# A change to a kernel

A Trainium2 kernel in Tile. Each change is traced through the code before it is run; then its result is given, and at the end why.

## The inputs

The reference program's inputs, by name, type and shape:

~~~text
x: float32 [4, 512, 256]
ctx_1024: float32 [4, 512, 256]
L0_xattn_Wq: float32 [256, 32]
L0_xattn_bq: float32 [32]
L0_xattn_Wk: float32 [256, 32]
L0_xattn_bk: float32 [32]
L0_xattn_Wv: float32 [256, 32]
L0_xattn_bv: float32 [32]
L0_xattn_Wo: float32 [32, 256]
L0_xattn_bo: float32 [256]
L0_ffn_ln_gamma: float32 [256]
L0_ffn_ln_beta: float32 [256]
L0_ffn_Wr: float32 [8, 256]
L0_ffn_W12: float32 [8, 2048, 256]
L0_ffn_W3: float32 [8, 256, 1024]
L1_xattn_Wq: float32 [256, 256]
L1_xattn_bq: float32 [256]
L1_xattn_Wkv: float32 [256, 512]
L1_xattn_bkv: float32 [512]
L1_xattn_Wout: float32 [256, 256]
L1_xattn_bout: float32 [256]
L1_ffn_gate_w: float32 [15, 256]
L1_ffn_fc1_w: float32 [15, 512, 256]
L1_ffn_fc1_b: float32 [15, 512]
L1_ffn_geglu_mult: float32 [15, 256]
L1_ffn_fc2_w: float32 [15, 256, 256]
L1_ffn_fc2_b: float32 [15, 256]
L1_ffn_s_fc1_w: float32 [1024, 256]
L1_ffn_s_fc1_b: float32 [1024]
L1_ffn_s_geglu_mult: float32 [512]
L1_ffn_s_fc2_w: float32 [256, 512]
L1_ffn_s_fc2_b: float32 [256]
~~~

## The kernel

This version passes the check below. Parts that the changes do not touch are left out, as marked.

~~~python
import math
from contextlib import ExitStack
import numpy as np
import concourse.bass as bass
import concourse.tile as tile
from concourse import mybir
from concourse.masks import make_identity, make_upper_triangular
from concourse._compat import with_exitstack
F32 = mybir.dt.float32
I32 = mybir.dt.int32
AF = mybir.ActivationFunctionType
ALU = mybir.AluOpType
AX = mybir.AxisListType
ENG = mybir.EngineType
PSUM = bass.MemoryType.PSUM
DRAM = bass.MemoryType.DRAM
P = 128
B, S, D = 4, 512, 256
T = B * S
NT = T // P
TB = S // P
DC = D // P
EPS = 1e-5
ATTN = {
# ... lines 25 to 27 left out
E0, K0, F0 = 8, 2, 1024
CAP = max(1, math.ceil(math.ceil(T * K0 * 1.25) / E0))
CT = CAP // P
SLOTS = E0 * CAP
CLAMP = 10000.0
E1, K1, F1 = 15, 3, 256
E1S = E1 + 2
FC = F1 // P
PAIR = 2 * P
NPAIR = (T * K1 + E1 * (PAIR - 1)) // PAIR
ROW = D + 2
WROW = DC * 2 * F1 + 2 * FC
@with_exitstack
def decoder_kernel(ctx: ExitStack, tc: tile.TileContext, a: dict, out: bass.AP):
    nc = tc.nc
    const = ctx.enter_context(tc.tile_pool(name="const", bufs=1))
    small = ctx.enter_context(tc.tile_pool(name="small", bufs=4))
    dram = ctx.enter_context(tc.tile_pool(name="dram", bufs=1, space=DRAM))
    def after(ins, earlier, reason):
        for e in earlier:
            tc.add_manual_dep(
                ins, e.name,
                mybir.DependencyInfo(mybir.DependencyClass.Sync, mybir.DependencyReason.DATA),
                reason=reason,
            )
    x = [const.tile([P, TB, D], F32, name=f"x{b}") for b in range(B)]
    ctxT = [const.tile([P, DC, S], F32, name=f"ctxT{b}") for b in range(B)]
    def load(name, eng=None, pool=const, tag=None):
        src = a[name]
        t = pool.tile(list(src.shape), F32, name=tag or name, tag=tag or name)
        (eng or nc.sync).dma_start(t, src)
        return t
    def load_row(name, eng=None):
        src = a[name]
        t = const.tile([P, src.shape[1]], F32, name=name)
        (eng or nc.sync).dma_start(t, src.to_broadcast([P, src.shape[1]]))
        return t
    aw = {}
    def load_attention(L, names):
        for n in names:
            aw[L, n] = (load_row if n in ("bv", "bo") else load)(f"{n}{L}")
    nc.sync.dma_start(x[0], a["x"][0])
    load_attention(0, ("Wq", "bq", "mask", "bo"))
    nc.sync.dma_start(ctxT[0], a["ctxT"][0])
    load_attention(0, ("Wk", "bk", "Wv", "bv", "Wo"))
    for b in range(1, B):
        nc.sync.dma_start(x[b], a["x"][b])
        inputs = nc.sync.dma_start(ctxT[b], a["ctxT"][b]).ins
    load_attention(1, ("Wq", "Wk", "Wv", "bq", "bk", "mask", "bv", "Wo", "bo"))
    gamma, beta = load_row("gamma"), load_row("beta")
    wr0 = load("WrT0")
    mult1 = load("mult1")
    ident = const.tile([P, P], F32, name="ident")
    make_identity(nc, ident)
    upper = const.tile([P, P], F32, name="upper")
    make_upper_triangular(nc, upper, 1.0, diag=False)
    ones = const.tile([P, P], F32, name="ones")
    nc.gpsimd.memset(ones, 1.0)
    iota0 = const.tile([P, NT, E0], F32, name="iota0")
    nc.gpsimd.iota(iota0, pattern=[[0, NT], [1, E0]], base=0, channel_multiplier=0, allow_small_or_imprecise_dtypes=True)
    steps1 = const.tile([P, E1, T // PAIR], F32, name="steps1")
    nc.gpsimd.iota(steps1, pattern=[[0, E1], [PAIR, T // PAIR]], base=0, channel_multiplier=0, allow_small_or_imprecise_dtypes=True)
    earlier1 = const.tile([P, E1, E1], F32, name="earlier1")
# ... lines 91 to 93 left out
        base=0, pattern=[[1, E1], [-1, E1]], channel_multiplier=0,
    )
    pairno = const.tile([P, NPAIR, E1], F32, name="pairno")
    nc.gpsimd.iota(pairno, pattern=[[1, NPAIR], [0, E1]], base=0, channel_multiplier=0, allow_small_or_imprecise_dtypes=True)
    token1 = const.tile([P, NT, K1], I32, name="token1")
    nc.gpsimd.iota(token1, pattern=[[P, NT], [T, K1]], base=0, channel_multiplier=1)
    iota1 = const.tile([P, NT, E1], F32, name="iota1")
    nc.gpsimd.iota(iota1, pattern=[[0, NT], [1, E1]], base=0, channel_multiplier=0, allow_small_or_imprecise_dtypes=True)
    spare = const.tile([P, K0, NT], F32, name="spare")
    nc.gpsimd.iota(spare, pattern=[[T, K0], [P, NT]], base=SLOTS, channel_multiplier=1, allow_small_or_imprecise_dtypes=True)
    slots = dram.tile([SLOTS + K0 * T, D], F32, name="slots")
    yslots = dram.tile([SLOTS, D], F32, name="yslots")
    xs = dram.tile([NPAIR * PAIR, ROW], F32, name="xs")
    y1 = dram.tile([K1 * T + NPAIR * PAIR, D], F32, name="y1")
    w2s = dram.tile([E1S, P, FC * D], F32, name="w2s")
    early = ExitStack()
    w0p = early.enter_context(tc.tile_pool(name="w0p", bufs=2))
    def load_w0(e):
        w12 = w0p.tile([P, DC, 2 * F0], F32, name="w12", tag="w12")
        w3 = w0p.tile([P, F0 // P, D], F32, name="w3", tag="w3")
        nc.sync.dma_start(w12, a["W12T"][e])
        nc.sync.dma_start(w3, a["W3T"][e])
        return w12, w3
    EB = 4
    filling = ExitStack()
    zp = filling.enter_context(tc.tile_pool(name="fill", bufs=1))
    zero = zp.tile([P, 8 * D], F32, name="zero")
    nc.gpsimd.memset(zero, 0.0)
    behind = zp.tile([P, NPAIR * 2], I32, name="behind")
    nc.gpsimd.iota(behind, pattern=[[P, NPAIR * 2]], base=K1 * T, channel_multiplier=1)
    empties = []
    for i in range(2):
        empty = zp.tile([P, EB, ROW], F32, name=f"empty{i}")
        nc.gpsimd.memset(empty, 0.0)
        empties.append(empty)
    step = 8 * P
    zeros, zeros1 = [], []
    for r in range(0, SLOTS, step):
        zeros.append(
            nc.scalar.dma_start(slots[r : r + step, :].rearrange("(p k) d -> p (k d)", p=P), zero).ins
        )
        after(zeros[-1], [inputs], "loads first")
    for r in range(0, NPAIR * PAIR, EB * P):
        empty = empties[r // (EB * P) % 2]
        nc.gpsimd.tensor_copy(
            empty[:, :, D : D + 1], behind[:, r // P : r // P + EB].unsqueeze(2).bitcast(F32)
        )
        zeros1.append(
            nc.scalar.dma_start(xs[r : r + EB * P, :].rearrange("(n p) d -> p n d", p=P), empty).ins
        )
        after(zeros1[-1], [inputs], "loads first")
    def layer_norm(o, i):
        n = i.shape[1]
        mv = small.tile([P, n, 2], F32, name="mv", tag="mv")
        for k in range(n):
            st = small.tile([P, 6], F32, name="st", tag="st")
            nc.vector.bn_stats(st, i[:, k, :])
            nc.vector.bn_aggr(mv[:, k, :], st)
        ve = small.tile([P, n], F32, name="ve", tag="ve")
        nc.vector.tensor_scalar(ve, mv[:, :, 1], EPS, None, ALU.add)
        sd = small.tile([P, n], F32, name="sd", tag="sd")
        nc.scalar.activation(sd, ve, AF.Sqrt)
        r = small.tile([P, n], F32, name="r", tag="r")
        nc.vector.reciprocal(r, sd)
        t = small.tile([P, n], F32, name="t", tag="t")
        nc.vector.tensor_tensor(t, ve, r, ALU.mult)
        nc.vector.tensor_tensor(t, t, r, ALU.mult)
        nc.vector.tensor_scalar(t, t, -0.5, 1.5, ALU.mult, ALU.add)
        rs = small.tile([P, n], F32, name="rs", tag="rs")
        nc.vector.tensor_tensor(rs, r, t, ALU.mult)
        for k in range(n):
            nc.vector.tensor_scalar(
                o[:, k, :], i[:, k, :], mv[:, k, 0:1], rs[:, k : k + 1], ALU.subtract, ALU.mult
            )
    def transpose_batch(psp, o, i, tag="misc"):
        for c in range(DC):
            pt = psp.tile([P, S], F32, name="pt", tag=tag)
            for k in range(TB):
                nc.tensor.transpose(pt[:, k * P : (k + 1) * P], i[:, k, c * P : (c + 1) * P], ident)
            if c % 2 == 0:
                nc.vector.tensor_copy(o[:, c, :], pt)
            else:
                nc.scalar.copy(o[:, c, :], pt)
    def over(t, n):
        return t.unsqueeze(2).to_broadcast([P, NT, n])
    def softmax(pool, logits, n, eps=0.0):
        m = pool.tile([P, NT], F32, name="sm_max")
        nc.vector.tensor_reduce(m, logits, AX.X, ALU.max)
        pr = pool.tile([P, NT, n], F32, name="sm_probs")
        nc.vector.tensor_tensor(pr, logits, over(m, n), ALU.subtract)
        nc.scalar.activation(pr, pr, AF.Exp)
        s = pool.tile([P, NT], F32, name="sm_sum")
# ... lines 186 to 191 left out
    def largest(pool, probs, iota, n, k):
        left = pool.tile([P, NT, n], F32, name="left")
        nc.vector.tensor_copy(left, probs)
        top, chosen, index = [], [], []
        for i in range(k):
            m = pool.tile([P, NT], F32, name=f"top{i}")
            nc.vector.tensor_reduce(m, left, AX.X, ALU.max)
            at = pool.tile([P, NT, n], F32, name=f"at{i}")
            nc.vector.tensor_tensor(at, left, over(m, n), ALU.is_equal)
            nc.vector.scalar_tensor_tensor(at, at, -float(n), iota, ALU.mult, ALU.add)
            ix = pool.tile([P, NT], F32, name=f"ix{i}")
            nc.vector.tensor_reduce(ix, at, AX.X, ALU.min)
            ch = pool.tile([P, NT, n], F32, name=f"ch{i}")
# ... lines 205 to 212 left out
    LEAD = 11
    def attention(L):
        p = ATTN[L]
        H, HD, G, STEP, HELP = p["H"], p["HD"], p["G"], p["STEP"], p["HELP"]
        W = {n: aw[L, n] for n in ("Wq", "Wk", "Wv", "Wo", "bq", "bk", "bv", "bo", "mask")}
        shared = L == 0
        VR = HD + 1
        pools = ExitStack()
        ap = pools.enter_context(tc.tile_pool(name=f"at{L}", bufs=2))
        wp = pools.enter_context(tc.tile_pool(name=f"atw{L}", bufs=3))
        ps_sc = pools.enter_context(tc.tile_pool(name=f"ps_sc{L}", bufs=3, space=PSUM))
        ps_av = pools.enter_context(tc.tile_pool(name=f"ps_av{L}", bufs=1, space=PSUM))
        ps_m = pools.enter_context(tc.tile_pool(name=f"ps_m{L}", bufs=1, space=PSUM))
        negmax = []
        for s in range(2):
            t = ap.tile([P, TB, P], F32, name=f"negmax{s}", bufs=1)
            nc.gpsimd.memset(t, 0.0)
            negmax.append(t)
        vs = []
        for i in range(2):
            v = ap.tile([P, TB, H * 32], F32, name=f"v{i}", bufs=1)
            nc.gpsimd.memset(v, 0.0)
            r = v.rearrange("p t (h i) -> p (t h) i", i=32)
            if shared:
                r = v.rearrange("p t (h i) -> p (t h) i", i=64)
                for s in range(2):
                    at = s * (32 + VR) + HD
                    nc.gpsimd.memset(r[:, :, at : at + 1], 1.0)
            else:
                nc.gpsimd.memset(r[:, :, HD : HD + 1], 1.0)
            vs.append(v)
        xnT, q, k, qa, av, o, oT = {}, {}, {}, {}, {}, {}, {}
        def normalize(b):
            xn = ap.tile([P, TB, D], F32, name="xn", tag="xn", bufs=1)
            layer_norm(xn, x[b])
            nc.gpsimd.tensor_tensor(x[b], x[b], W["bo"].unsqueeze(1).to_broadcast([P, TB, D]), ALU.add)
            xnT[b] = (xn, ap.tile([P, DC, S], F32, name="xnT", tag="xnT"))
        def turn(b, c):
            xn, t = xnT[b]
            pt = ps_m.tile([P, S], F32, name="pt", tag="misc")
            for i in range(TB):
                nc.tensor.transpose(pt[:, i * P : (i + 1) * P], xn[:, i, c * P : (c + 1) * P], ident)
            (nc.vector.tensor_copy if c == 0 else nc.scalar.copy)(t[:, c, :], pt)
        def values(b, half):
            v = vs[b % 2]
            kts = range(TB) if shared else range(2 * half, 2 * half + 2)
            n = H * HD
            pv = ps_m.tile([P, len(kts), n], F32, name="pv", tag="misc")
# ... lines 261 to 284 left out
        def project(b, g, n):
            rhs = xnT[b][1] if n == "q" else ctxT[b]
            pp = ps_m.tile([P, S], F32, name="pp", tag="misc")
# ... lines 288 to 292 left out
            for s in range(2):
# ... lines 294 to 296 left out
                t = wp.tile([P, S], F32, name=n + "T", tag=n + "T", bufs=4)
                one = n == "k" and shared
                nc.scalar.activation(
                    t, pp, AF.Identity, bias=W["b" + n][:, 2 * g + s : 2 * g + s + 1],
                    scale=1.0 if one else W["mask"][:, s : s + 1],
                )
                (q if n == "q" else k)[b, g, s] = t
        def maximum(u, i):
            b, g, s = u
            qt, jj = divmod(i, 2)
            sc = ps_sc.tile([P, 2, S], F32, name="sc", tag="sc")
            for j2 in range(2):
                j = 2 * jj + j2
                nc.tensor.matmul(
                    sc[:, j2, :], q[u][32 * j : 32 * j + 32, qt * P : (qt + 1) * P],
                    k[u][32 * j : 32 * j + 32, :], start=True, stop=True,
                )
            heads = negmax[s].rearrange("p t (j i) -> p t j i", i=32)
            nc.vector.tensor_reduce(
                heads[:, qt, 2 * jj : 2 * jj + 2, HELP[s]], sc, AX.X, ALU.max, negate=True
            )
        def helper(u):
            b, g, s = u
            pt = ps_m.tile([P, S], F32, name="ptm", tag="misc")
            for qt in range(TB):
                nc.tensor.transpose(pt[:, qt * P : (qt + 1) * P], negmax[s][:, qt, :], ident)
            t = wp.tile([P, S], F32, name="qa", tag="qa", bufs=2)
            nc.vector.tensor_tensor(t, pt, q.pop(u), ALU.add)
            qa[u] = t
        es = {}
        def exponential(u, i):
            kt, jj = divmod(i, 2)
            sc = ps_sc.tile([P, 2, S], F32, name="sct", tag="sc")
            for j2 in range(2):
                j = 2 * jj + j2
                nc.tensor.matmul(
                    sc[:, j2, :], k[u][32 * j : 32 * j + 32, kt * P : (kt + 1) * P],
                    qa[u][32 * j : 32 * j + 32, :], start=True, stop=True,
                )
            t = wp.tile([P, 2, S], F32, name="es", tag="es", bufs=6)
            nc.scalar.activation(t, sc, AF.Exp, scale=p["scale"])
            es[u, kt, jj] = t
        def weigh(u, kt):
            b, g, s = u
            first, last = (s == 0, s == 1) if shared else (True, True)
            if kt == 0 and first:
                av[b, g] = ps_av.tile([P, S], F32, name="av", tag="av")
            for j in range(4):
                h = 32 * (8 * g + 2 * j + s)
                nc.tensor.matmul(
                    av[b, g][32 * j : 32 * j + 32, :], vs[b % 2][:, kt, h : h + 32],
                    es[u, kt, j // 2][:, j % 2, :],
                    start=(first and kt == 0), stop=(last and kt == TB - 1),
                )
        def divide(u):
            b, g, s = u
            avs = wp.tile([P, S], F32, name="avs", tag="avs", bufs=2)
            nc.scalar.copy(avs, av[b, g])
            def rest():
                pa = ps_m.tile([P, TB, P], F32, name="pa", tag="misc")
                for qt in range(TB):
                    nc.tensor.transpose(pa[:, qt, :], avs[:, qt * P : (qt + 1) * P], ident)
                n = 2 if shared else 1
                r = pa.rearrange("p t (j i) -> p (t j) i", i=32)[:, :, : n * VR]
                r = r.rearrange("p m (s i) -> p m s i", i=VR)
                rec = small.tile([P, TB * 4, n], F32, name="rec", tag="rec")
                nc.vector.reciprocal(rec, r[:, :, :, HD])
                if (b not in o):
                    o[b] = ap.tile([P, TB, H * HD], F32, name="o", tag="o")
                if shared:
                    nc.vector.tensor_tensor(
                        o[b].rearrange("p t (j s i) -> p (t j) s i", s=2, i=HD), r[:, :, :, :HD],
                        rec.unsqueeze(3).to_broadcast([P, TB * 4, 2, HD]), ALU.mult,
                    )
                else:
                    nc.vector.tensor_tensor(
                        o[b].rearrange("p t (g j s i) -> p t g j s i", g=G, s=2, i=HD)[:, :, g, :, s, :],
                        pa.rearrange("p t (j i) -> p t j i", i=32)[:, :, :, :HD],
                        rec.rearrange("p (t j) s -> p t (j s)", t=TB).unsqueeze(3).to_broadcast([P, TB, 4, HD]),
                        ALU.mult,
                    )
            return rest
        KO = min(P, H * HD)
        def turn_back(b, c):
            pt = ps_m.tile([P, S], F32, name="po_t", tag="misc")
            for qt in range(TB):
                nc.tensor.transpose(pt[:KO, qt * P : (qt + 1) * P], o[b][:, qt, c * KO : (c + 1) * KO], ident)
            if c == 0:
                oT[b] = ap.tile([P, G, S], F32, name="oT", tag="oT")
            nc.scalar.copy(oT[b][:KO, c, :], pt[:KO, :])
        def output(b, half):
            po = ps_m.tile([P, 2, D], F32, name="po", tag="misc")
            for i in range(2):
                qt = 2 * half + i
                for c in range(G):
                    nc.tensor.matmul(
                        po[:, i, :], oT[b][:KO, c, qt * P : (qt + 1) * P], W["Wo"][:KO, c, :],
                        start=(c == 0), stop=(c == G - 1),
                    )
            xs = x[b][:, 2 * half : 2 * half + 2, :]
            nc.vector.tensor_tensor(xs, po, xs, ALU.add)
        units = [(b, g, s) for b in range(B) for g in range(G) for s in range(2)]
        N = len(units)
        U = 2 * G
        others = []
        for b in range(B):
            at = 8 * U * b - LEAD
            others.append((at - 9, lambda b=b: normalize(b)))
            for c in range(DC):
                others.append((at - 6 + c, lambda b=b, c=c: turn(b, c)))
            for g in range(G):
                at = 8 * (U * b + 2 * g) - LEAD
                for i, n in enumerate("kq"):
                    others.append((at - 4 + i, lambda b=b, g=g, n=n: project(b, g, n)))
            at = 8 * U * b
            for half in range(1 if shared else 2):
                others.append((at - 3 + half, lambda b=b, half=half: values(b, half)))
            end = 8 * U * (b + 1)
            for c in range(G):
# ... lines 416 to 419 left out
        for n, u in enumerate(units):
            others.append((8 * n - 2, lambda u=u: helper(u)))
            if not shared or u[2] == 1:
                others.append((8 * n + 11, lambda u=u: rest.pop(u)()))
        steps = {}
        busy = set()
        for at, f in sorted(others, key=lambda x: x[0]):
            while at in busy:
                at += 1
            busy.add(at)
            steps[at] = f
        first, last = min(steps), max(max(steps), 8 * N + 12)
        with tc.manual_schedule(engines={ENG.PE, ENG.DVE, ENG.Activation}):
            for t in range(first, last + 1):
                n, i = divmod(t + LEAD, 8)
                if 0 <= n < N:
                    maximum(units[n], i)
                n, i = divmod(t, 8)
                if 0 <= n < N:
                    exponential(units[n], i)
                n, i = divmod(t - 3, 8)
                if 0 <= n < N and i % 2 == 0:
                    u = units[n]
                    weigh(u, i // 2)
                    if i == 6 and (not shared or u[2] == 1):
                        rest[u] = divide(u)
                if t in steps:
                    steps[t]()
        pools.close()
    attention(0)
    filling.close()
    with tc.tile_pool(name="m0", bufs=1) as mp:
        xn2 = mp.tile([P, NT, D], F32, name="xn2")
        logits = mp.tile([P, NT, E0], F32, name="logits")
        with tc.tile_pool(name="m0r", bufs=2) as mr, tc.tile_pool(
            name="ps_r", bufs=2, space=PSUM
        ) as ps_r, tc.tile_pool(name="ps_l", bufs=1, space=PSUM) as ps_l:
            lg = ps_l.tile([P, NT, E0], F32, name="lg")
            for b in range(B):
                xa = mr.tile([P, TB, D], F32, name="xa", tag="xa")
                layer_norm(xa, x[b])
                xb = xn2[:, b * TB : (b + 1) * TB, :]
                layer_norm(xb, xa)
                nc.gpsimd.tensor_tensor(xb, xb, gamma.unsqueeze(1).to_broadcast([P, TB, D]), ALU.mult)
                nc.gpsimd.tensor_tensor(xb, xb, beta.unsqueeze(1).to_broadcast([P, TB, D]), ALU.add)
                xbT = mr.tile([P, DC, S], F32, name="xbT", tag="xbT")
                transpose_batch(ps_r, xbT, xb)
                for k in range(TB):
                    for c in range(DC):
                        nc.tensor.matmul(
                            lg[:, b * TB + k, :], xbT[:, c, k * P : (k + 1) * P], wr0[:, c, :],
                            start=(c == 0), stop=(c == DC - 1),
                        )
            nc.vector.tensor_scalar(logits, lg, -CLAMP, CLAMP, ALU.max, ALU.min)
            def rt(name, shape=(NT, E0)):
                return mp.tile([P, *shape], F32, name=name)
            probs = softmax(mp, logits, E0, 1e-12)
            top, chosen, index = largest(mp, probs, iota0, E0, K0)
            both = rt("both")
            nc.vector.tensor_tensor(both, chosen[0], chosen[1], ALU.add)
            flat = both.rearrange("p t e -> p (t e)")
            before = ps_r.tile([P, NT, E0], F32, name="before", tag="before", bufs=1)
            nc.tensor.matmul(before.rearrange("p t e -> p (t e)"), upper, flat, start=True, stop=True)
            total = ps_r.tile([P, NT, E0], F32, name="total", tag="total", bufs=1)
# ... lines 484 to 496 left out
            for k in range(K0):
# ... lines 498 to 506 left out
                gi = mp.tile([P, NT], I32, name=f"gi{k}")
# ... lines 508 to 514 left out
                pi = mp.tile([P, NT], I32, name=f"pi{k}")
# ... lines 516 to 520 left out
            for t in range(NT):
                for k in range(K0):
# ... lines 523 to 528 left out
                    after(ins, zeros, "zeros under the rows")
                    tc.declare_no_dep(ins, group="puts", reason="disjoint rows")
                    tc.add_to_no_dep_group("puts", ins)
                    puts.append(ins)
        with tc.tile_pool(name="m0w", bufs=2) as mw, tc.tile_pool(
            name="ps_h", bufs=2, space=PSUM
        ) as ps_h, tc.tile_pool(
            name="ps_y", bufs=2, space=PSUM
        ) as ps_y, tc.tile_pool(name="ps_t", bufs=1, space=PSUM) as ps_t:
            halves = ((0, 2), (2, CT))
            NF = F0 // P
            def scale_w2(e):
                t = mw.tile([P, FC, D], F32, name="w2r", tag="w2r")
                nc.sync.dma_start(t, a["fc2T"][e])
                o = mw.tile([P, FC, D], F32, name="w2o", tag="w2o")
                for f in range(FC):
                    nc.scalar.mul(o[:, f, :], t[:, f, :], mult1[:, e, f : f + 1])
                nc.sync.dma_start(w2s[e], o.rearrange("p f d -> p (f d)"))
            for e in range(E0):
                w12, w3 = load_w0(e)
                for i in range(e * E1S // E0, (e + 1) * E1S // E0):
                    scale_w2(i)
                rows = mw.tile([P, CT, D], F32, name="rows", tag="rows")
                read = nc.scalar.dma_start(
                    rows, slots[e * CAP : (e + 1) * CAP, :].rearrange("(t p) d -> p t d", p=P)
                )
                after(read.ins, puts, "rows in the slots")
                rT = mw.tile([P, DC, CAP], F32, name="rT", tag="rT")
                for c in range(DC):
                    pt = ps_t.tile([P, 2 * S], F32, name="prt", tag="prt")
                    for i in range(CT):
                        nc.tensor.transpose(pt[:, i * P : (i + 1) * P], rows[:, i, c * P : (c + 1) * P], ident)
                    nc.vector.tensor_copy(rT[:, c, :], pt[:, :CAP])
                ysb = mw.tile([P, CT, D], F32, name="ysb", tag="ysb")
                for lo, hi in halves:
                    n = (hi - lo) * P
                    hT = mw.tile([P, NF, 3 * P], F32, name="hT", tag="hT")
                    for f in range(NF):
                        pg = ps_h.tile([P, 3 * P], F32, name="pg", tag="pg")
                        pu = ps_h.tile([P, 3 * P], F32, name="pu", tag="pu")
                        for ph, col in ((pg, f * P), (pu, F0 + f * P)):
                            for c in range(DC):
                                nc.tensor.matmul(
                                    ph[:, :n], w12[:, c, col : col + P], rT[:, c, lo * P : hi * P],
                                    start=(c == 0), stop=(c == DC - 1),
                                )
                        sg = mw.tile([P, 3 * P], F32, name="sg", tag="sg")
                        nc.scalar.activation(sg[:, :n], pg[:, :n], AF.Silu)
                        nc.vector.tensor_tensor(hT[:, f, :n], pu[:, :n], sg[:, :n], ALU.mult)
                    for i in range(lo, hi):
                        py = ps_y.tile([P, D], F32, name="py", tag="py")
# ... lines 580 to 588 left out
        with tc.tile_pool(name="m0y", bufs=8) as my:
            for t in range(NT):
                b, i = divmod(t, TB)
                for k in range(K0):
                    yr = my.tile([P, D], F32, name="yr", tag="yr")
# ... lines 594 to 604 left out
    with tc.tile_pool(name="m1", bufs=1) as mp, tc.tile_pool(name="m1w", bufs=2) as mw, tc.tile_pool(
        name="ps1", bufs=2, space=PSUM
    ) as ps1:
        routing = ExitStack()
        mr = routing.enter_context(tc.tile_pool(name="m1r", bufs=1))
        gw = load("gateT", pool=mp)
        fc2b = load("fc2b", pool=mp)
        xT = [mp.tile([P, DC, S], F32, name=f"xT{b}") for b in range(B)]
        xn1 = mr.tile([P, NT, D], F32, name="xn1")
        comb = mp.tile([P, NT, E1 + 1], F32, name="comb")
        combT = mp.tile([E1 + 1, T], F32, name="combT")
        lg = ps1.tile([P, NT, E1], F32, name="lg1", tag="py")
        for b in range(B):
            xn = xn1[:, b * TB : (b + 1) * TB, :]
            layer_norm(xn, x[b])
            transpose_batch(ps1, xT[b], xn, "pt")
            for k in range(TB):
                t = b * TB + k
                for c in range(DC):
                    nc.tensor.matmul(
                        lg[:, t, :], xT[b][:, c, k * P : (k + 1) * P], gw[:, c, :],
                        start=(c == 0), stop=(c == DC - 1),
                    )
        logits = mr.tile([P, NT, E1], F32, name="logits1")
        nc.vector.tensor_copy(logits, lg)
        probs = softmax(mr, logits, E1)
        top, chosen, _ = largest(mr, probs, iota1, E1, K1)
        picked = mr.tile([P, NT, E1], F32, name="picked")
# ... lines 633 to 636 left out
        before = ps1.tile([P, NT, E1], F32, name="before1", tag="pg")
        nc.tensor.matmul(before.rearrange("p t e -> p (t e)"), upper, flat, start=True, stop=True)
        total = ps1.tile([P, NT, E1], F32, name="total1", tag="pv")
        nc.tensor.matmul(total.rearrange("p t e -> p (t e)"), ones, flat, start=True, stop=True)
        base = mr.tile([P, NT + 1, E1], F32, name="base1")
# ... lines 642 to 644 left out
        while sh < NT + 1:
            nxt = mr.tile([P, NT + 1, E1], F32, name=f"base1_{sh}")
# ... lines 647 to 649 left out
        full = mr.tile([P, E1, T // PAIR], F32, name="full")
# ... lines 651 to 653 left out
        pairs = mr.tile([P, E1], F32, name="pairs")
        nc.vector.tensor_reduce(pairs, full, AX.X, ALU.add)
        lower = mr.tile([P, E1, E1], F32, name="lower")
# ... lines 657 to 659 left out
        first = mr.tile([P, E1], F32, name="first")
        nc.vector.tensor_reduce(first, lower, AX.X, ALU.add)
        end = mr.tile([P, E1], F32, name="end")
        nc.vector.tensor_tensor(end, first, pairs, ALU.add)
        over1 = mr.tile([P, NPAIR, E1], F32, name="over1")
# ... lines 665 to 667 left out
        pe = mr.tile([P, NPAIR], F32, name="pe")
        nc.vector.tensor_reduce(pe[:1], over1[:1], AX.X, ALU.add)
        nc.vector.tensor_scalar(pe[:1], pe[:1], float(E1 - 1), None, ALU.min)
        pei = mp.tile([P, NPAIR], I32, name="pei")
        nc.vector.tensor_copy(pei[:1], pe[:1])
        nc.vector.tensor_scalar(first, first, float(PAIR), None, ALU.mult)
        place = mr.tile([P, NT, E1], F32, name="place")
# ... lines 675 to 677 left out
        for k in range(K1):
            sel = mr.tile([P, NT, E1], F32, name=f"sel1_{k}")
            nc.vector.tensor_tensor(sel, chosen[k], place, ALU.mult)
            at = mr.tile([P, NT], F32, name=f"at1_{k}")
            nc.vector.tensor_reduce(at, sel, AX.X, ALU.add)
            pi = mr.tile([P, NT], I32, name=f"pi1_{k}")
            nc.vector.tensor_copy(pi, at)
            put1.append(pi)
        s = mr.tile([P, NT], F32, name="chosen_sum")
# ... lines 687 to 691 left out
        w1k = mr.tile([P, K1, NT], F32, name="w1k")
# ... lines 693 to 695 left out
        for t in range(NT):
            rows1 = mr.tile([P, K1, ROW], F32, name="rows1", tag="rows1", bufs=2)
# ... lines 698 to 716 left out
        for b in range(B):
            pc = ps1.tile([P, S], F32, name="pc", tag="pt")
# ... lines 719 to 723 left out
        def weights(e, tag, bufs, pool):
            w = pool.tile([P, WROW], F32, name=tag, tag=tag, bufs=bufs)
            w2 = pool.tile([P, FC * D], F32, name=tag + "2", tag=tag + "2", bufs=bufs)
            if isinstance(e, int):
                nc.sync.dma_start(w, a["w1p"][e])
                nc.sync.dma_start(w2, w2s[e])
            else:
                nc.sync.dma_start(w, a["w1p"][bass.ds(e, 1)].rearrange("o p n -> p (o n)"))
                nc.sync.dma_start(w2, w2s[bass.ds(e, 1)].rearrange("o p n -> p (o n)"))
            w1 = w[:, : DC * 2 * F1].rearrange("p (c n) -> p c n", c=DC)
            return w1, w2.rearrange("p (c n) -> p c n", c=FC), w[:, DC * 2 * F1 :]
        def hidden(aT, w1, b1, rhs, n):
            for f in range(FC):
                pg = ps1.tile([P, S], F32, name="pg1", tag="pg")
                pv = ps1.tile([P, S], F32, name="pv1", tag="pv")
# ... lines 739 to 744 left out
                gl = mw.tile([P, S], F32, name="gl", tag="gl", bufs=2)
# ... lines 746 to 749 left out
        both = [weights(E1 + i, f"ws{i}", 1, mw) for i in range(2)]
        def shared_expert(b):
            aTs = []
            for i, (w1, w2, b1) in enumerate(both):
                aT = mw.tile([P, FC, S], F32, name=f"aTs{i}", tag=f"aTs{i}", bufs=1)
                hidden(aT, w1, b1, xT[b], S)
                aTs.append((aT, w2))
            for k in range(TB):
                py = ps1.tile([P, D], F32, name="py1", tag="py")
# ... lines 759 to 765 left out
        def biases(b):
            for k in range(TB):
                t = b * TB + k
                pb = ps1.tile([P, D], F32, name="pb", tag="py")
                nc.tensor.matmul(pb, combT[:, t * P : (t + 1) * P], fc2b, start=True, stop=True)
                nc.vector.tensor_tensor(x[b][:, k, :], pb, x[b][:, k, :], ALU.add)
# ... lines 772 to 775 left out
        mq = pairpool.enter_context(tc.tile_pool(name="m1p", bufs=1))
        w1s, rows1s, rTs, aT1s = {}, {}, {}, {}
        def fetch(p):
            e = nc.sync.value_load(pei[0:1, p : p + 1], min_val=0, max_val=E1 - 1)
            w1s[p] = weights(e, "wp", 3, mq)
            rows = mq.tile([P, 2, ROW], F32, name="rows", tag="rows", bufs=5)
            read = nc.sync.dma_start(
                rows, xs[p * PAIR : (p + 1) * PAIR, :].rearrange("(s p) d -> p s d", p=P)
            )
            after(read.ins, puts1, "rows in their places")
            rows1s[p] = rows
        def turn_pair(p):
            pt = ps1.tile([P, DC, PAIR], F32, name="ptp", tag="pt")
            for c in range(DC):
                for i in range(2):
                    nc.tensor.transpose(
                        pt[:, c, i * P : (i + 1) * P], rows1s[p][:, i, c * P : (c + 1) * P], ident
                    )
            rTs[p] = mq.tile([P, DC, PAIR], F32, name="rTp", tag="rTp", bufs=2)
            nc.vector.tensor_copy(rTs[p], pt)
        def hidden_pair(p):
            w1, _, b1 = w1s[p]
            aT1s[p] = mq.tile([P, FC, PAIR], F32, name="aTp", tag="aTp", bufs=2)
            hidden(aT1s[p], w1, b1, rTs.pop(p), PAIR)
        adds = []
        def output_pair(p):
            aT, (_, w2, _), rows = aT1s.pop(p), w1s.pop(p), rows1s.pop(p)
            py = ps1.tile([P, 2, D], F32, name="pyp", tag="py")
            ysb = mq.tile([P, 2, D], F32, name="ysb1", tag="ysb1", bufs=4)
# ... lines 805 to 830 left out
        for b in range(B):
# ... lines 832 to 834 left out
            for k in range(K1):
                yr = mq.tile([P, TB, D], F32, name="yr1", tag="yr1", bufs=3)
# ... lines 837 to 842 left out
def _chunks(w, L):
    p = ATTN[L]
    w = w.reshape(-1, p["G"], 4, 2 * p["HD"])
    o = np.zeros((w.shape[0], p["G"], 4, 32), np.float32)
    o[:, :, :, : 2 * p["HD"]] = w
    return o.reshape(w.shape[0], -1)
def _units(v, L, helper):
    p = ATTN[L]
    o = np.zeros((p["G"], 2, 4, 32), np.float32)
    v = v.reshape(p["G"], 4, 2, p["HD"])
    for s in range(2):
        for r in (0, 1) if L == 0 and helper else (s,):
            o[:, s, :, r * p["STEP"] : r * p["STEP"] + p["HD"]] = v[:, :, r]
        o[:, s, :, p["HELP"][s]] = helper
    return np.ascontiguousarray(o.reshape(-1, P).T)
def _rows(w):
    return np.ascontiguousarray(w.reshape(-1, P, w.shape[1]).transpose(1, 0, 2))
def _arrays(i):
    i = {k: np.asarray(v) for k, v in i.items()}
    a = {}
    def tokens(v):
        return np.ascontiguousarray(v.reshape(B, TB, P, D).transpose(0, 2, 1, 3))
# ... lines 865 to 877 left out
    for L, (wq, wk, wv, wo, bq, bk, bv, bo) in attn.items():
# ... lines 879 to 881 left out
        a[f"bq{L}"], a[f"bk{L}"] = _units(bq, L, 0.0), _units(bk, L, 1.0)
        a[f"mask{L}"] = _units(np.ones_like(bq), L, 0.0)[:, :2]
        a[f"bv{L}"], a[f"bo{L}"] = bv[None], bo[None]
        a[f"Wo{L}"] = _rows(wo) if L else np.pad(wo, ((0, P - wo.shape[0]), (0, 0)))[:, None]
    a["gamma"], a["beta"] = i["L0_ffn_ln_gamma"][None], i["L0_ffn_ln_beta"][None]
    a["WrT0"] = _rows(i["L0_ffn_Wr"].T)
    a["W12T"] = np.ascontiguousarray(
        i["L0_ffn_W12"].transpose(0, 2, 1).reshape(E0, DC, P, 2 * F0).transpose(0, 2, 1, 3)
    )
    a["W3T"] = np.ascontiguousarray(
        i["L0_ffn_W3"].transpose(0, 2, 1).reshape(E0, F0 // P, P, D).transpose(0, 2, 1, 3)
    )
    f = {n: i[f"L1_ffn_{n}"] for n in ("fc1_w", "fc1_b", "geglu_mult", "fc2_w", "fc2_b")}
    s = {n: i[f"L1_ffn_s_{n}"] for n in f}
    w1 = np.concatenate([f["fc1_w"], s["fc1_w"].reshape(2, 2, F1, D).transpose(1, 0, 2, 3).reshape(2, 2 * F1, D)])
    b1 = np.concatenate([f["fc1_b"], s["fc1_b"].reshape(2, 2, F1).transpose(1, 0, 2).reshape(2, 2 * F1)])
    w2 = np.concatenate([f["fc2_w"], s["fc2_w"].reshape(D, 2, F1).transpose(1, 0, 2)])
    mult = np.concatenate([f["geglu_mult"], s["geglu_mult"].reshape(2, F1)])
    def parts(v, n):
        return v.reshape(E1S, -1, P, n).transpose(0, 2, 1, 3).reshape(E1S, P, -1)
# ... lines 902 to 907 left out
def kernel(**inputs):
    import concourse.bacc as bacc
    from concourse.bass_utils import run_bass_kernel_spmd
    nc = bacc.Bacc("TRN2", target_bir_lowering=False, num_devices=1)
    host = {f"in_{k}_dram": v for k, v in _arrays(inputs).items()}
    a = {k[3:-5]: nc.dram_tensor(k, v.shape, F32, kind="ExternalInput").ap() for k, v in host.items()}
    out = nc.dram_tensor("out_0_dram", (B, P, TB, D), F32, kind="ExternalOutput").ap()
    with tile.TileContext(nc) as tc:
        decoder_kernel(tc, a, out)
    r = run_bass_kernel_spmd(nc, [host], core_ids=[0])
    got = np.asarray(r.results[0]["out_0_dram"])
    return np.ascontiguousarray(got.transpose(0, 2, 1, 3).reshape(B, S, D))
~~~

## The check

Each version is built for the chip and then run in the instruction-level simulator with its race detector on. The run must end, and the outputs must be finite and agree with the reference within bounds. A version can fail by a data race, a semaphore race, a deadlock, NaN or inf, wrong values, a read of memory that it has not written, or a refusal by the build. The simulator fills memory that was never written with NaN and refuses most reads of bytes that still belong to an earlier tile. Tile gives a tile its slot at its first write; tiles of one tag take their slots in the order in which the code first writes them, while other ready work may be reordered; a deadlock over slots is found when the kernel is built.

## Change 1, to the kernel above

~~~diff
--- before.py
+++ after.py
@@ -74,7 +74,7 @@
         nc.sync.dma_start(x[b], a["x"][b])
         inputs = nc.sync.dma_start(ctxT[b], a["ctxT"][b]).ins
     load_attention(1, ("Wq", "Wk", "Wv", "bq", "bk", "mask", "bv", "Wo", "bo"))
-    gamma, beta = load_row("gamma"), load_row("beta")
+    affine0 = load("affine0")
     wr0 = load("WrT0")
     mult1 = load("mult1")
     ident = const.tile([P, P], F32, name="ident")
@@ -114,63 +114,84 @@
         nc.sync.dma_start(w12, a["W12T"][e])
         nc.sync.dma_start(w3, a["W3T"][e])
         return w12, w3
-    EB = 4
     filling = ExitStack()
     zp = filling.enter_context(tc.tile_pool(name="fill", bufs=1))
     zero = zp.tile([P, 8 * D], F32, name="zero")
     nc.gpsimd.memset(zero, 0.0)
-    behind = zp.tile([P, NPAIR * 2], I32, name="behind")
-    nc.gpsimd.iota(behind, pattern=[[P, NPAIR * 2]], base=K1 * T, channel_multiplier=1)
-    empties = []
-    for i in range(2):
-        empty = zp.tile([P, EB, ROW], F32, name=f"empty{i}")
-        nc.gpsimd.memset(empty, 0.0)
-        empties.append(empty)
-    step = 8 * P
-    zeros, zeros1 = [], []
-    for r in range(0, SLOTS, step):
+    zeros = []
+    for r in range(0, SLOTS, 8 * P):
         zeros.append(
-            nc.scalar.dma_start(slots[r : r + step, :].rearrange("(p k) d -> p (k d)", p=P), zero).ins
+            nc.sync.dma_start(slots[r : r + 8 * P, :].rearrange("(p k) d -> p (k d)", p=P), zero).ins
         )
         after(zeros[-1], [inputs], "loads first")
-    for r in range(0, NPAIR * PAIR, EB * P):
-        empty = empties[r // (EB * P) % 2]
-        nc.gpsimd.tensor_copy(
-            empty[:, :, D : D + 1], behind[:, r // P : r // P + EB].unsqueeze(2).bitcast(F32)
-        )
-        zeros1.append(
-            nc.scalar.dma_start(xs[r : r + EB * P, :].rearrange("(n p) d -> p n d", p=P), empty).ins
-        )
-        after(zeros1[-1], [inputs], "loads first")
-    def layer_norm(o, i):
+    def layer_norm(o, i, twice=False):
         n = i.shape[1]
         mv = small.tile([P, n, 2], F32, name="mv", tag="mv")
-        for k in range(n):
+        v = {}
+        def moments(k):
             st = small.tile([P, 6], F32, name="st", tag="st")
             nc.vector.bn_stats(st, i[:, k, :])
             nc.vector.bn_aggr(mv[:, k, :], st)
-        ve = small.tile([P, n], F32, name="ve", tag="ve")
-        nc.vector.tensor_scalar(ve, mv[:, :, 1], EPS, None, ALU.add)
-        sd = small.tile([P, n], F32, name="sd", tag="sd")
-        nc.scalar.activation(sd, ve, AF.Sqrt)
-        r = small.tile([P, n], F32, name="r", tag="r")
-        nc.vector.reciprocal(r, sd)
-        t = small.tile([P, n], F32, name="t", tag="t")
-        nc.vector.tensor_tensor(t, ve, r, ALU.mult)
-        nc.vector.tensor_tensor(t, t, r, ALU.mult)
-        nc.vector.tensor_scalar(t, t, -0.5, 1.5, ALU.mult, ALU.add)
-        rs = small.tile([P, n], F32, name="rs", tag="rs")
-        nc.vector.tensor_tensor(rs, r, t, ALU.mult)
-        for k in range(n):
-            nc.vector.tensor_scalar(
-                o[:, k, :], i[:, k, :], mv[:, k, 0:1], rs[:, k : k + 1], ALU.subtract, ALU.mult
+        def inverse_root(var):
+            ve = small.tile([P, n], F32, name="ve", tag="ve")
+            nc.vector.tensor_scalar(ve, var, EPS, None, ALU.add)
+            r = small.tile([P, n], F32, name="r", tag="r")
+            nc.vector.tensor_scalar(r.bitcast(I32), ve.bitcast(I32), 1, None, ALU.logical_shift_right)
+            nc.vector.tensor_scalar(r.bitcast(I32), r.bitcast(I32), -1.0, float(0x5F3759DF), ALU.mult, ALU.add)
+            t = small.tile([P, n], F32, name="t", tag="t")
+            for _ in range(3):
+                nc.vector.tensor_tensor(t, ve, r, ALU.mult)
+                nc.vector.tensor_tensor(t, t, r, ALU.mult)
+                nc.vector.tensor_scalar(t, t, -0.5, 1.5, ALU.mult, ALU.add)
+                nc.vector.tensor_tensor(r, r, t, ALU.mult)
+                yield
+            v["r"] = r
+        def factors():
+            yield from inverse_root(mv[:, :, 1])
+            rs = v["r"]
+            if twice:
+                var = small.tile([P, n], F32, name="var", tag="var")
+                nc.vector.tensor_tensor(var, mv[:, :, 1], rs, ALU.mult)
+                nc.vector.tensor_tensor(var, var, rs, ALU.mult)
+                yield from inverse_root(var)
+                both = small.tile([P, n], F32, name="rs2", tag="rs2")
+                nc.vector.tensor_tensor(both, rs, v["r"], ALU.mult)
+                rs = both
+            shift = small.tile([P, n], F32, name="shift", tag="shift")
+            nc.vector.scalar_tensor_tensor(shift, mv[:, :, 0], -1.0, rs, ALU.mult, ALU.mult)
+            v["rs"], v["shift"] = rs, shift
+            yield
+        def apply(k):
+            nc.scalar.activation(
+                o[:, k, :], i[:, k, :], AF.Identity,
+                bias=v["shift"][:, k : k + 1], scale=v["rs"][:, k : k + 1],
             )
-    def transpose_batch(psp, o, i, tag="misc"):
+        def work():
+            for k in range(n):
+                moments(k)
+                yield
+            yield from factors()
+            for k in range(n):
+                apply(k)
+                yield
+        return work()
+    def now(steps):
+        for _ in steps:
+            pass
+    def scaled(o, pt, c):
+        g, b = affine0[:, 0, c : c + 1], affine0[:, 1, c : c + 1]
+        if c % 2 == 0:
+            nc.vector.tensor_scalar(o, pt, g, b, ALU.mult, ALU.add)
+        else:
+            nc.scalar.activation(o, pt, AF.Identity, bias=b, scale=g)
+    def transpose_batch(psp, o, i, tag="misc", evict=None):
         for c in range(DC):
             pt = psp.tile([P, S], F32, name="pt", tag=tag)
             for k in range(TB):
                 nc.tensor.transpose(pt[:, k * P : (k + 1) * P], i[:, k, c * P : (c + 1) * P], ident)
-            if c % 2 == 0:
+            if evict:
+                evict(o[:, c, :], pt, c)
+            elif c % 2 == 0:
                 nc.vector.tensor_copy(o[:, c, :], pt)
             else:
                 nc.scalar.copy(o[:, c, :], pt)
@@ -220,7 +241,7 @@
         pools = ExitStack()
         ap = pools.enter_context(tc.tile_pool(name=f"at{L}", bufs=2))
         wp = pools.enter_context(tc.tile_pool(name=f"atw{L}", bufs=3))
-        ps_sc = pools.enter_context(tc.tile_pool(name=f"ps_sc{L}", bufs=3, space=PSUM))
+        ps_sc = pools.enter_context(tc.tile_pool(name=f"ps_sc{L}", bufs=6, space=PSUM))
         ps_av = pools.enter_context(tc.tile_pool(name=f"ps_av{L}", bufs=1, space=PSUM))
         ps_m = pools.enter_context(tc.tile_pool(name=f"ps_m{L}", bufs=1, space=PSUM))
         negmax = []
@@ -244,9 +265,9 @@
         xnT, q, k, qa, av, o, oT = {}, {}, {}, {}, {}, {}, {}
         def normalize(b):
             xn = ap.tile([P, TB, D], F32, name="xn", tag="xn", bufs=1)
-            layer_norm(xn, x[b])
+            xnT[b] = (xn, ap.tile([P, DC, S], F32, name="xnT", tag="xnT"))
+            yield from layer_norm(xn, x[b])
             nc.gpsimd.tensor_tensor(x[b], x[b], W["bo"].unsqueeze(1).to_broadcast([P, TB, D]), ALU.add)
-            xnT[b] = (xn, ap.tile([P, DC, S], F32, name="xnT", tag="xnT"))
         def turn(b, c):
             xn, t = xnT[b]
             pt = ps_m.tile([P, S], F32, name="pt", tag="misc")
@@ -301,19 +322,18 @@
                     scale=1.0 if one else W["mask"][:, s : s + 1],
                 )
                 (q if n == "q" else k)[b, g, s] = t
-        def maximum(u, i):
+        def maximum(u, i, j2):
             b, g, s = u
             qt, jj = divmod(i, 2)
-            sc = ps_sc.tile([P, 2, S], F32, name="sc", tag="sc")
-            for j2 in range(2):
-                j = 2 * jj + j2
-                nc.tensor.matmul(
-                    sc[:, j2, :], q[u][32 * j : 32 * j + 32, qt * P : (qt + 1) * P],
-                    k[u][32 * j : 32 * j + 32, :], start=True, stop=True,
-                )
+            j = 2 * jj + j2
+            sc = ps_sc.tile([P, S], F32, name="sc", tag="sc")
+            nc.tensor.matmul(
+                sc, q[u][32 * j : 32 * j + 32, qt * P : (qt + 1) * P], k[u][32 * j : 32 * j + 32, :],
+                start=True, stop=True,
+            )
             heads = negmax[s].rearrange("p t (j i) -> p t j i", i=32)
             nc.vector.tensor_reduce(
-                heads[:, qt, 2 * jj : 2 * jj + 2, HELP[s]], sc, AX.X, ALU.max, negate=True
+                heads[:, qt, j, HELP[s] : HELP[s] + 1], sc, AX.X, ALU.max, negate=True
             )
         def helper(u):
             b, g, s = u
@@ -324,18 +344,17 @@
             nc.vector.tensor_tensor(t, pt, q.pop(u), ALU.add)
             qa[u] = t
         es = {}
-        def exponential(u, i):
+        def exponential(u, i, j2):
             kt, jj = divmod(i, 2)
-            sc = ps_sc.tile([P, 2, S], F32, name="sct", tag="sc")
-            for j2 in range(2):
-                j = 2 * jj + j2
-                nc.tensor.matmul(
-                    sc[:, j2, :], k[u][32 * j : 32 * j + 32, kt * P : (kt + 1) * P],
-                    qa[u][32 * j : 32 * j + 32, :], start=True, stop=True,
-                )
-            t = wp.tile([P, 2, S], F32, name="es", tag="es", bufs=6)
+            j = 2 * jj + j2
+            sc = ps_sc.tile([P, S], F32, name="sct", tag="sc")
+            nc.tensor.matmul(
+                sc, k[u][32 * j : 32 * j + 32, kt * P : (kt + 1) * P], qa[u][32 * j : 32 * j + 32, :],
+                start=True, stop=True,
+            )
+            t = wp.tile([P, S], F32, name="es", tag="es", bufs=12)
             nc.scalar.activation(t, sc, AF.Exp, scale=p["scale"])
-            es[u, kt, jj] = t
+            es[u, kt, j] = t
         def weigh(u, kt):
             b, g, s = u
             first, last = (s == 0, s == 1) if shared else (True, True)
@@ -345,7 +364,7 @@
                 h = 32 * (8 * g + 2 * j + s)
                 nc.tensor.matmul(
                     av[b, g][32 * j : 32 * j + 32, :], vs[b % 2][:, kt, h : h + 32],
-                    es[u, kt, j // 2][:, j % 2, :],
+                    es[u, kt, j],
                     start=(first and kt == 0), stop=(last and kt == TB - 1),
                 )
         def divide(u):
@@ -398,10 +417,10 @@
         units = [(b, g, s) for b in range(B) for g in range(G) for s in range(2)]
         N = len(units)
         U = 2 * G
-        others = []
+        others, beside = [], []
         for b in range(B):
             at = 8 * U * b - LEAD
-            others.append((at - 9, lambda b=b: normalize(b)))
+            beside.append((at - 18, lambda b=b: normalize(b)))
             for c in range(DC):
                 others.append((at - 6 + c, lambda b=b, c=c: turn(b, c)))
             for g in range(G):
@@ -428,26 +447,35 @@
                 at += 1
             busy.add(at)
             steps[at] = f
-        first, last = min(steps), max(max(steps), 8 * N + 12)
+        along = {}
+        for at, f in beside:
+            along[at] = f
+        first, last = min(min(steps), min(along)), max(max(steps), 8 * N + 12)
+        pieces = iter(())
         with tc.manual_schedule(engines={ENG.PE, ENG.DVE, ENG.Activation}):
             for t in range(first, last + 1):
-                n, i = divmod(t + LEAD, 8)
-                if 0 <= n < N:
-                    maximum(units[n], i)
-                n, i = divmod(t, 8)
-                if 0 <= n < N:
-                    exponential(units[n], i)
+                for j2 in range(2):
+                    n, i = divmod(t + LEAD, 8)
+                    if 0 <= n < N:
+                        maximum(units[n], i, j2)
+                    n, i = divmod(t, 8)
+                    if 0 <= n < N:
+                        exponential(units[n], i, j2)
                 n, i = divmod(t - 3, 8)
                 if 0 <= n < N and i % 2 == 0:
                     u = units[n]
                     weigh(u, i // 2)
                     if i == 6 and (not shared or u[2] == 1):
                         rest[u] = divide(u)
+                if t in along:
+                    pieces = along[t]()
+                next(pieces, None)
                 if t in steps:
                     steps[t]()
         pools.close()
     attention(0)
     filling.close()
+    zeros1 = []
     with tc.tile_pool(name="m0", bufs=1) as mp:
         xn2 = mp.tile([P, NT, D], F32, name="xn2")
         logits = mp.tile([P, NT, E0], F32, name="logits")
@@ -456,14 +484,10 @@
         ) as ps_r, tc.tile_pool(name="ps_l", bufs=1, space=PSUM) as ps_l:
             lg = ps_l.tile([P, NT, E0], F32, name="lg")
             for b in range(B):
-                xa = mr.tile([P, TB, D], F32, name="xa", tag="xa")
-                layer_norm(xa, x[b])
                 xb = xn2[:, b * TB : (b + 1) * TB, :]
-                layer_norm(xb, xa)
-                nc.gpsimd.tensor_tensor(xb, xb, gamma.unsqueeze(1).to_broadcast([P, TB, D]), ALU.mult)
-                nc.gpsimd.tensor_tensor(xb, xb, beta.unsqueeze(1).to_broadcast([P, TB, D]), ALU.add)
+                now(layer_norm(xb, x[b], twice=True))
                 xbT = mr.tile([P, DC, S], F32, name="xbT", tag="xbT")
-                transpose_batch(ps_r, xbT, xb)
+                transpose_batch(ps_r, xbT, xb, evict=scaled)
                 for k in range(TB):
                     for c in range(DC):
                         nc.tensor.matmul(
@@ -537,6 +561,22 @@
         ) as ps_y, tc.tile_pool(name="ps_t", bufs=1, space=PSUM) as ps_t:
             halves = ((0, 2), (2, CT))
             NF = F0 // P
+            EB = 4
+            behind = mw.tile([P, NPAIR * 2], I32, name="behind", bufs=1)
+            nc.gpsimd.iota(behind, pattern=[[P, NPAIR * 2]], base=K1 * T, channel_multiplier=1)
+            empties = []
+            for i in range(2):
+                empty = mw.tile([P, EB, ROW], F32, name=f"empty{i}", bufs=1)
+                nc.gpsimd.memset(empty, 0.0)
+                empties.append(empty)
+            def fill(i):
+                empty = empties[i % 2]
+                nc.gpsimd.tensor_copy(
+                    empty[:, :, D : D + 1], behind[:, i * EB : (i + 1) * EB].unsqueeze(2).bitcast(F32)
+                )
+                at = xs[i * EB * P : (i + 1) * EB * P, :]
+                zeros1.append(nc.sync.dma_start(at.rearrange("(n p) d -> p n d", p=P), empty).ins)
+            fills = NPAIR * 2 // EB
             def scale_w2(e):
                 t = mw.tile([P, FC, D], F32, name="w2r", tag="w2r")
                 nc.sync.dma_start(t, a["fc2T"][e])
@@ -548,6 +588,8 @@
                 w12, w3 = load_w0(e)
                 for i in range(e * E1S // E0, (e + 1) * E1S // E0):
                     scale_w2(i)
+                for i in range(e * fills // E0, (e + 1) * fills // E0):
+                    fill(i)
                 rows = mw.tile([P, CT, D], F32, name="rows", tag="rows")
                 read = nc.scalar.dma_start(
                     rows, slots[e * CAP : (e + 1) * CAP, :].rearrange("(t p) d -> p t d", p=P)
@@ -558,7 +600,7 @@
                     pt = ps_t.tile([P, 2 * S], F32, name="prt", tag="prt")
                     for i in range(CT):
                         nc.tensor.transpose(pt[:, i * P : (i + 1) * P], rows[:, i, c * P : (c + 1) * P], ident)
-                    nc.vector.tensor_copy(rT[:, c, :], pt[:, :CAP])
+                    scaled(rT[:, c, :], pt[:, :CAP], c)
                 ysb = mw.tile([P, CT, D], F32, name="ysb", tag="ysb")
                 for lo, hi in halves:
                     n = (hi - lo) * P
@@ -616,7 +658,7 @@
         lg = ps1.tile([P, NT, E1], F32, name="lg1", tag="py")
         for b in range(B):
             xn = xn1[:, b * TB : (b + 1) * TB, :]
-            layer_norm(xn, x[b])
+            now(layer_norm(xn, x[b]))
             transpose_batch(ps1, xT[b], xn, "pt")
             for k in range(TB):
                 t = b * TB + k
@@ -883,7 +925,7 @@
         a[f"mask{L}"] = _units(np.ones_like(bq), L, 0.0)[:, :2]
         a[f"bv{L}"], a[f"bo{L}"] = bv[None], bo[None]
         a[f"Wo{L}"] = _rows(wo) if L else np.pad(wo, ((0, P - wo.shape[0]), (0, 0)))[:, None]
-    a["gamma"], a["beta"] = i["L0_ffn_ln_gamma"][None], i["L0_ffn_ln_beta"][None]
+    a["affine0"] = np.stack([i["L0_ffn_ln_gamma"], i["L0_ffn_ln_beta"]]).reshape(2, DC, P).transpose(2, 0, 1)
     a["WrT0"] = _rows(i["L0_ffn_Wr"].T)
     a["W12T"] = np.ascontiguousarray(
         i["L0_ffn_W12"].transpose(0, 2, 1).reshape(E0, DC, P, 2 * F0).transpose(0, 2, 1, 3)
~~~

### Trace

1. The diff, in order.
 - Constants: `gamma` and `beta` rows (1 KiB each per partition) give way to `affine0`, [128, 2, 2].
 - Fill: `zero` goes to `slots` from `nc.sync`; the `xs` fill leaves this place.
 - `layer_norm` becomes a generator over tags `mv`, `st`, `ve`, `r`, `t`, `var`, `rs2`, `shift`. Its root is a bit trick with Newton steps, and the final scaling moves to ScalarE.
 - New `now`, `scaled` and the `evict` argument.
 - Attention: `ps_sc` goes from 3 two-bank tiles to 6 one-bank tiles; `es` goes from 6 tiles of [128, 2, 512] to 12 of [128, 512].
 - `normalize` moves from `others` to `beside`, one piece per trip.
 - MoE 0: one double norm, affine applied after the transposes, `behind`/`empties`/`fill` in `mw`, `zeros1` built there.
 - Host: `affine0` array.

2. Does `affine0` hold what `scaled` reads? `np.stack([gamma, beta]).reshape(2, DC, P).transpose(2, 0, 1)` gives element [p, j, c] = vector j at c·128+p. After the transpose of chunk c, partition p of `pt` is feature c·128+p. `affine0[:, 0, c : c + 1]` is therefore the right gamma. The array is a strided view, but so is `_units(...)[:, :2]` for `mask`, and `load` takes its shape from the source. The load writes the tile before any use, and both scalars are fp32.

3. Is the root right? `ve` is positive through EPS. Its bits shifted right by one give about 5.3e8, and the next instruction computes `-1·v + 0x5F3759DF` on int32 data. The Trainium skill's VectorE page says arithmetic is fp32 and exact only below 2^24, so the result near 1e9 is rounded by up to some tens of units, about 1e-5 in the mantissa. That only perturbs the seed. A seed error of 3.4% goes to about 1.7e-3, then 4e-6, then below fp32 rounding after `for _ in range(3)`. The shift is a separate instruction, so bit and arithmetic operations are not mixed. How the builder encodes the immediate `1` for a shift is not printed; an integer over an I32 view is the natural form for the raw pattern which bit mode wants.

4. Is `twice` the same function? The first output has mean 0 and variance var·rs². The code forms `var = mv[:, :, 1]*rs*rs`, takes its inverse root with EPS, multiplies by `rs`, and sets `shift = -mean·rs`. `apply` computes x·rs+shift. This equals two norms. The first `r` stays in use as `rs` while the second `inverse_root` allocates another `r`; tag `r` has four slots, so both can be live.

5. Does `normalize` finish before `turn` reads? For batch b with `at = 8*U*b - 11`, the start is trip at−18. Four moments fill at−18..at−15; three Newton yields and the shift yield fill at−14..at−11; four `apply` pieces fill at−10..at−7. The next call, at−6, runs the gpsimd add. `turn(b, 0)` is at at−6 or later, and `next(pieces, None)` stands before `steps[t]()`. `xnT[b]` is set in the first piece.
 For layer 0 `Wo` has one chunk, so G = 1 and batches are 16 trips apart: b=0 starts at −29 and ends at −17; b=1 starts at −13. The last, b=3, starts at 19 and ends at 31, well before the range ends. No generator is replaced half done. `first` includes `min(along)`, so trip −29 exists.
 The single `xn` slot is rewritten from at−10; the previous `turn` trips lie earlier in program order, so its release does not wait on later code.

6. Does removing `normalize` from `busy` reorder steps? Items are placed in ascending order at the first free trip, so fewer items only move some earlier, never before their own `at`, and their order remains. `project`, `values` and `helper` keep their nominal bounds, and `turn` is covered by step 5.

7. Score tiles: 6 + 1 + 1 = 8 banks, exactly PSUM. Each trip makes up to two `sc` and two `sct`. With six slots, a matmul waits on the reader of the earlier tile whose slot it takes, which is emitted earlier on DVE or ACT. All three engines follow code order, so a cycle would need a reader behind the matmul that waits on it; none is. Matmuls of row tiles j and j+1 write different tiles, thus different banks, as the Trainium skill's PSUM page requires of row tiles.

8. `es`: `weigh(u, kt)` runs on trip 8n+2kt+3, after exponentials of trips 2kt..2kt+3: 8 tiles, under 12. The keys are now `(u, kt, j)` with j = 2jj+j2 over 0..3, and `weigh` reads `es[u, kt, j]` for j in range(4). The reduce writes [P, 1] from [P, 512] at `heads[:, qt, j, HELP[s]]`, the same places as before, so all four qt by four j columns are written before `helper`.

9. The `xs` fill: NPAIR = (6144+3825)//256 = 38, so `fills` = 76//4 = 19. e=0 takes 0..1, e=4 takes 9..10, e=7 takes 16..18. Row 19·512 = 9728 = NPAIR·PAIR, full cover. `empty` is memset whole, then column D written, before each DMA. Reuse two fills later is a tracked write after a DMA read. `zeros1` is filled before the layer 1 routing code that scatters into `xs`; the lines that consume it are left out (698 to 716), but the list is complete by then and the fetch still has `after(read.ins, puts1, ...)`.

10. `slots` fill: rows 0, 1024, .. 4096 cover SLOTS = 5120, and `after(ins, zeros, ...)` remains. Empty slots now become beta after `scaled` instead of zero: finite, and they belong to no token; the combine lines are left out. Both consumers of raw `xn2`, the router and the expert rows, get the affine exactly once.

11. `scaled(rT[:, c, :], pt[:, :CAP], c)`: c=1 is now a ScalarE read of 640 fp32 from a two-bank PSUM tile, within the 4K free limit. Its output is SBUF, and its scalars are SBUF pointers, legal for ScalarE.

12. SBUF in the expert phase. `mw`: 8192 (`w2r`, `w2o`) + 10240×3 (`rows`, `rT`, `ysb`) + 24576 (`hT`) + 3072 (`sg`) = 66560, plus `behind` 320 and `empties` 8256 = 75136. `w0p` is 49152, `small` about 1536, constants about 55400, and `m0` has 16384 for `xn2` plus routing tiles partly left out, about 10 to 12 KB. The sum is near 207000 to 210000 of the roughly 212800 bytes available, about 208 KiB. Net growth is about 6.7 KB, since 2048 for gamma and beta leaves. The total cannot be formed exactly; the estimate fits narrowly.

13. Weighing: no race, slot cycle or unwritten read was found. The riskiest new access is `turn` reading `xn` from the piecewise norm, closed by `next(pieces, None)` standing ahead of `steps[t]()` with the twelfth piece at at−7. What remains is the narrow SBUF sum and the integer immediate. The forecast is a pass, with a build refusal as the main alternative.

Verdict before the run: it passes the check (chance of passing: 77 in 100).

### Result

The version passed the check. It also gave the right result on a Trainium2 chip.

## Why change 1 passed

A near version produced NaN or inf:

~~~text
NonfiniteError: pt_233 has 16384 nan elements, 25%
~~~

From that version to this one:

~~~diff
--- before.py
+++ after.py
@@ -421,5 +421,5 @@
         for b in range(B):
             at = 8 * U * b - LEAD
-            beside.append((at - 16, lambda b=b: normalize(b)))
+            beside.append((at - 18, lambda b=b: normalize(b)))
             for c in range(DC):
                 others.append((at - 6 + c, lambda b=b, c=c: turn(b, c)))
~~~

The easiest place to break is the handover from the piecewise norm to `turn`. Each trip runs one `next(pieces, None)`, and `normalize` needs twelve pieces before `xn` is whole: four `moments`, three Newton yields, one for `shift`, four `apply`.

With `beside.append((at - 18, lambda b=b: normalize(b)))` the pieces fill at−18 to at−7. The thirteenth call, at−6, adds `bo`, and `turn(b, 0)` runs at at−6 at the earliest, after that call. So all four blocks of `xn` are written before the transposes read them.

The near version starts at `at - 16`. Its `apply` pieces fall on at−8 to at−5, so at at−6 only `apply(0)` to `apply(2)` have been issued, and `turn(b, 0)` transposes `xn[:, 3, :]` before its write. The message fits by count: `pt` is [128, 512], 65536 elements, and 16384 are one [128, 128] block, 25%. `turn(b, 1)`, a trip later, would already have the fourth block. The batch is likely the first, whose slot was never written; the message does not name it.

The rule comes from the code: Tile orders a read only after writes already issued, so the trip numbers alone guarantee the data.

The trace in hindsight. The forecast was right, and step 5 decided it: its placement of pieces at−18 to at−7 and of the reader at at−6 recounts exactly, and step 13 names that access as the riskiest. Recounted: 8 banks, 19 fills ending at row 9728, 8 live `es` tiles against 12, `mw` at 75136 bytes, `w0p` at 49152.

Two steps rested on guesses: step 3 on how the builder encodes the shift immediate, and step 12 on constants and routing tiles partly left out. The pass settles both, since the build fitted and the values held, also on the chip. Steps 9 and 10 leaned on left-out consumers of `zeros1` and of the slots; the pass shows no fault there.

To carry over. When a computation is cut into pieces issued one per trip of a hand-made schedule, count every yield from the start trip and check that the last write is issued before the first trip that reads its tile.
